# A change to a kernel

A Trainium2 kernel in raw Bass. Each change is traced through the code before it is run; then its result is given, and at the end why.

## The inputs

From the reference program:

~~~python
kernel_name = 'mk_gnn_ffn_d2_gnn_r8_99e1e2'
~~~

The reference program's inputs, by name, type and shape:

~~~text
x: float32 [1250, 512]
src: int32 [20000]
dst: int32 [20000]
L0_gnn_W: float32 [512, 1536]
L0_ffn_gate_w: float32 [512, 8]
L0_ffn_w1: float32 [8, 512, 256]
L0_ffn_w2: float32 [8, 256, 256]
L0_ffn_w3: float32 [8, 256, 512]
L0_ffn_n1: float32 [8, 256]
L0_ffn_n2: float32 [8, 256]
L1_gnn_W: float32 [512, 512]
L1_gnn_b: float32 [512]
L1_gnn_gamma: float32 [512]
L1_gnn_beta: float32 [512]
L1_ffn_w_gating: float32 [512, 6]
L1_ffn_gamma: float32 [512]
L1_ffn_w1: float32 [6, 512, 256]
L1_ffn_w2: float32 [6, 256, 512]
~~~

## The kernel

This version passes the check below. Parts that the changes do not touch are left out, as marked.

~~~python
# ... lines 1 to 3 stand in the diff
F32 = mybir.dt.float32
BF16 = mybir.dt.bfloat16
I32 = mybir.dt.int32
U32 = mybir.dt.uint32
U16 = mybir.dt.uint16
ALU = mybir.AluOpType
ACT = mybir.ActivationFunctionType
X_AXIS = mybir.AxisListType.X
N, E = 1250, 20000
P, T = 125, 10
D, C = 512, 4
HEADS, DH = 8, 64
EP, ET = 125, 160
HALF = N // 2
SHIFT = 12
# ... lines 19 to 26 stand in the diff
E1, H1 = 6, 256
MT1 = (N + E1 * (TM - 1)) // TM
LANES = 3
LN_EPS, RMS_EPS, GATE_EPS = 1e-5, 1e-6, 1e-9
assert E == EP * ET and N == P * T and MT0 % LANES == 0 and MT1 % LANES == 0
assert WIN * EP < 2 ** SHIFT and GEN_WIN * EP < 2 ** SHIFT and ET % GEN_WIN == 0
PIECES = ((0, 512), (512, 1024), (1024, N))
TPIECES = ((0, 4), (4, 8), (8, 10))
KPIECES = ((0, 417), (417, 834), (834, N))
# ... lines 36 to 41 left out
def above_zero(eng, sem, value):
    if not (isinstance(value, int) and value <= 0):
        eng.wait_ge(sem, value)
def gnn_moe_kernel(nc, x, src, dst, L0_gnn_W, L0_ffn_gate_w, L0_ffn_w1, L0_ffn_w2, L0_ffn_w3,
# ... lines 46 to 50 left out
    slots1_d = nc.dram_tensor("slots1_d", (MT1 * TM, D), F32).ap()
    made0_d = nc.dram_tensor("made0_d", (MT0 * TM, D), F32).ap()
    made1_d = nc.dram_tensor("made1_d", (MT1 * TM, D), F32).ap()
    with ExitStack() as ctx:
        def sb(name, shape, dt=F32):
            return ctx.enter_context(nc.sbuf_tensor(name, shape, dt))
        def sem(name):
            return ctx.enter_context(nc.semaphore(name))
        X = sb("X", [P, T, D])
        XN = sb("XN", [P, T, D])
        XT = sb("XT", [128, C, N])
        R_W = sb("R_W", [128, 6144])
        R_B = sb("R_B", [128, 22500])
        R_A = sb("R_A", [128, 7680])
        Wqkv = R_W[:, :].rearrange("p (c n) -> p c n", c=C)
        QT = R_B[:, 0:5000].rearrange("p (j n) -> p j n", j=4)
        KT = R_B[:, 5000:10000].rearrange("p (j n) -> p j n", j=4)
        LNB = [R_B[0:P, 10000 + 1250 * b:10000 + 1250 * b + N] for b in range(2)]
# ... lines 69 to 95 stand in the diff
        N1B = R_W[:, 0:2048]
        N2B = R_W[:, 2048:4096]
        WG = R_W[:, 4096:6144].rearrange("p (c n) -> p c n", c=C)
        def lane(off, n):
            return [R_A[:, 2560 * k + off:2560 * k + off + n] for k in range(LANES)]
        def ring(off, width, n):
            return [R_A[:, off + width * k:off + width * k + width] for k in range(n)]
# ... lines 103 to 107 left out
        CS_A = XT[0:P, :, :]
        CS_B = XN[:, :, :].rearrange("p i d -> p (i d)")[:, 0:C * N].rearrange("p (i n) -> p i n", i=C)
        CS_C = R_B[0:P, 10000:10000 + (T - 2 * C) * N].rearrange("p (i n) -> p i n", i=T - 2 * C)
        counts_of = [part[:, i, :] for part, n in ((CS_A, C), (CS_B, C), (CS_C, T - 2 * C)) for i in range(n)]
        HS = [R_B[0:P, 12544 + D * i:12544 + D * i + D] for i in range(T)]
        BIAS, GAMMA, BETA = (R_B[:, 6144 + 512 * k:6656 + 512 * k] for k in range(3))
        AGT = R_A[:, 0:C * N].rearrange("p (c n) -> p c n", c=C)
        HG = [R_B[0:P, 18688 + D * k:18688 + D * k + D] for k in range(3)]
        XM = [R_W[0:P, D * i:D * i + D] for i in range(8)] + [R_B[0:P, 20224 + D * k:20224 + D * k + D] for k in range(2)]
        W1B = R_B[:, 0:6144].rearrange("p (e n) -> p e n", e=E1)
        GAM1 = R_B[:, 7680:8192]
        W2B = R_B[:, 12544:18688].rearrange("p (e n) -> p e n", e=E1)
        rows = [R_A[0:P, D * n:D * n + D] if n < 12 else R_B[0:P, D * (n - 12):D * (n - 12) + D]
# ... lines 121 to 126 stand in the diff
        spans = sb("spans", [T, 8])
        ctl_f = sb("ctl_f", [1, 32])
        ctl = sb("ctl", [1, 32], I32)
# ... lines 130 to 142 left out
        before = sb("before", [128, 128])
# ... lines 144 to 151 left out
        mask = R_A[0:P, 7160:7400].rearrange("p (a b c) -> p a b c", a=3, b=10)
        place = R_A[0:128, 7400:7480].rearrange("p (a b) -> p a b", a=10)
        cnt = sb("cnt", [128, 5, 8])
        cnt_i = sb("cnt_i", [128, 8], I32)
        owner = R_B[0:1, 12288:12288 + 8 * MT0].rearrange("p (t e) -> p t e", e=8)
        owner_f = sb("owner_f", [1, MT0])
        owner_i = sb("owner_i", [1, MT0], I32)
        slot_f = sb("slot_f", [P, 2, T])
        slot = sb("slot", [P, 2, T], I32)
        gates = sb("gates", [P, 4, T])
        sq = [R_B[:, 12544 + H0 * k:12544 + H0 * k + H0] for k in range(LANES)]
        ssum = sb("ssum", [128, LANES])
        rms = sb("rms", [128, LANES])
        ps = ctx.enter_context(nc.psum_tensor("ps", [128, 8 * 512], F32))
        def bank(b, rows=128, cols=512, off=0):
            return ps[0:rows, 512 * b + off:512 * b + off + cols]
        normed = [XN[:, i, :] for i in range(T)]
# ... lines 169 to 176 stand in the diff
            gate_in w1e_in w2e_in w3e_in nrm_in log_made mask_made rank_made gen_fold
            slot_made gate_step gate_exp rows_out xs_in0 xs_in1 xs_in2 xs_turned xs_moved h1_made g1_made
            ss_made rms_made n1_made h1_turned h1_moved h2_made g2_made ss2_made
# ... lines 180 to 188 left out
        def S(n):
            return s[n]
# ... lines 191 to 195 left out
        G0 = MT0 // LANES
        @block.sync
        def _(sp):
# ... lines 199 to 207 stand in the diff
            def store_counts(b):
# ... lines 209 to 215 stand in the diff
                store_counts(b)
            def load_logs(i):
                if i > 1:
                    sp.wait_ge(S("z_made"), 6 * PAIRS * (i - 1))
                sp.dma_start(LNB[i % 2], logs_d[i * P:i * P + P, :]).then_inc(logs_in[i % 2], 16)
            sp.wait_ge(S("logs_out"), 16 * T)
# ... lines 222 to 227 stand in the diff
                sp.dma_start(count_rows[i % 5], counts_d[i * P:i * P + P, :]).then_inc(count_rows_in[i % 5], 16)
            load_logs(2)
            load_logs(3)
# ... lines 231 to 246 left out
            def mix_loads(slots, made, groups, ins, turned, outs, moved, meanwhile=None):
                def load(t, k, wait):
                    if wait is not None:
                        sp.wait_ge(turned, wait)
                    sp.dma_start(xs[k][:, :], slots[bass.ds(t * TM, TM), :]).then_inc(ins[k], 16)
                def store(t, k, g):
                    sp.wait_ge(moved, g * LANES + k + 1)
                    sp.dma_start(made[bass.ds(t * TM, TM), :], ys[k][:, :]).then_inc(outs[k], 16)
# ... lines 255 to 266 left out
            sp.wait_ge(S("counts_out"), 16 * T)
# ... lines 268 to 289 left out
            sp.dma_start(CS_C, counts_d[2 * C * P:N, :].rearrange("(i p) d -> p i d", p=P)).then_inc(S("counts_in2"), 16)
# ... lines 291 to 306 left out
            for i in range(T):
                sp.wait_ge(S("x_stored"), i + 1)
                sp.dma_start(out[P * i:P * i + P, :], X[:, i, :]).then_inc(S("out_done"), 16)
            sp.wait_ge(S("out_done"), 16 * T)
            sp.wait_ge(S("zeros_out"), 32)
        @block.tensor
        def _(pe):
            pe.wait_ge(S("consts"), 1)
            pe.wait_ge(S("idx_step"), 5)
            for k in range(3):
                for r in range(2):
                    ins = pe.transpose(bank(6, EP, 80, (2 * k + r) * 80), idx_f[:, k, EP * r:EP * r + EP],
                                       ident[0:80, 0:80])
            ins.then_inc(S("idx_turned"), 1)
            pe.wait_ge(S("diag_made"), 4)
            pe.matmul(bank(7, T, 320), ones[0:80, 0:T], span_diag.rearrange("p k q -> p (k q)"),
                      start=True, stop=True).then_inc(S("span_sums"), 1)
            pe.wait_ge(S("span_step"), 8)
            for k in range(2):
                ins = pe.matmul(bank(7, 1, T, 320 + 16 * k), spans[:, 6 + k:7 + k], ident[0:T, 0:T],
                                start=True, stop=True)
# ... lines 328 to 382 stand in the diff
                    ins = pe.matmul(bank(2, P, n_exp, 8 * i), XT[:, c, i * P:i * P + P],
                                    gate_w[:, c, 0:n_exp], start=c == 0, stop=c == C - 1,
                                    skip_group_check=True)
                return ins
            def row_turner(made0, n0, source, n_exp=0):
                def turn_row(i):
                    pe.wait_ge(S("xn_made"), made0 + i + 1)
                    above_zero(pe, S("xt_moved"), n0 + i - 1 if i > 1 else n0)
                    for c in range(C):
                        ins = pe.transpose(bank(i % 2, 128, P, c * P), source[i][:, c * 128:c * 128 + 128],
                                           ident[0:P, 0:P])
                    ins.then_inc(S("xt_turned"), 1)
                    if n_exp and i:
                        pe.wait_ge(S("xt_moved"), n0 + i)
                        route(i - 1, n_exp)
                return turn_row
            def turn_rows(made0, n0, source, n_exp=0):
# ... lines 400 to 427 stand in the diff
                if n < 0:
                    return
                u, b = n // BLOCKS, n % BLOCKS
# ... lines 431 to 434 left out
            def scores(u, thirds):
                i, j = u // PAIRS, u % PAIRS
                for t in thirds:
                    a, z = KPIECES[t]
                    g = 3 * u + t
                    for h in range(2):
                        r = DH * h
                        above_zero(pe, S("z_made"), 2 * (g - 2) + h + 1 if g > 1 else 0)
                        pe.matmul(bank(2 * h + g % 2, P, z - a), QT[r:r + DH, j, i * P:i * P + P],
                                  KT[r:r + DH, j, a:z], start=True, stop=True).then_inc(S("s_made"), 1)
# ... lines 445 to 467 left out
            def turn_output(u):
                pe.wait_ge(S("ot_moved"), u + 1)
                above_zero(pe, S("x_added"), 2 * u)
                pe.transpose(bank(7, P, 128, 256), OT[u % 2], ident[:, :]).then_inc(S("ot_turned"), 1)
# ... lines 472 to 484 left out
            def rank(mask_sem, mask_v, m, made):
                pe.wait_ge(mask_sem, mask_v)
                pe.matmul(bank(3, P, 8 * T), before[0:P, 0:P], m, start=True, stop=True)
                pe.matmul(bank(3, 128, 8 * T, 128), ones[0:P, :], m, start=True, stop=True,
                          skip_group_check=True).then_inc(made, 1)
            pe.wait_ge(S("gate_in"), 16)
            turn_rows(T, T, normed, E0)
            pe.wait_ge(S("xt_moved"), 2 * T)
# ... lines 493 to 496 left out
            def turn_lane(k, bk, source, n, turned, rows_=TM):
# ... lines 498 to 500 left out
                ins.then_inc(turned, 1)
# ... lines 502 to 543 left out
            def third_product(t):
                pe.wait_ge(S("h2_moved"), t + 1)
                above_zero(pe, S("y_moved"), t - 1)
                product(6 + t % 2, norm2T[t % 2], W3E, expert[t], 2, D).then_inc(S("y_made"), 1)
# ... lines 548 to 600 left out
            pe.wait_ge(S("xt_moved"), 3 * T)
# ... lines 602 to 606 left out
            def mix1(g, guard):
# ... lines 608 to 621 left out
                for k in lanes_:
                    pe.wait_ge(S("gg_moved"), g * LANES + k + 1)
                    expert_product(k, 2 * k + 1, hT[k], W2B, e[k], 2, D, S("yy_made"))
            mix1(0, False)
            with pe.Fori(1, MT1 // LANES) as g:
                mix1(g, True)
        @block.scalar
# ... lines 629 to 674 stand in the diff
                    act.wait_ge(S("xt_turned"), n0 + i + 1)
                    act.activation(XT[:, :, i * P:i * P + P],
                                   bank(i % 2, 128, C * P).rearrange("p (c n) -> p c n", c=C), ACT.Copy)\
                       .then_inc(S("xt_moved"), 1)
                return move_row
            def move_rows(n0):
# ... lines 681 to 696 stand in the diff
                               scale=-1.0, accum_out=den[:, 2 * (u % 2) + h:2 * (u % 2) + h + 1])\
                   .then_inc(S("p_made"), 1)
            def move_block(u, b):
                act.wait_ge(S("p_turned"), BLOCKS * u + b + 1)
                above_zero(act, S("o_made"), u - 1)
                act.activation(PT[u % 2][:, 4 * b:4 * b + 4, :],
                               bank(4 + ring_at(u, b) % 3, P, 4 * P).rearrange("p (i n) -> p i n", n=P),
                               ACT.Copy).then_inc(S("pt_moved_a"), 1)
            def move_output(u):
                act.wait_ge(S("o_made"), u + 1)
                above_zero(act, S("ot_turned"), u - 1)
                act.activation(OT[u % 2], bank(7, 128, P), ACT.Copy).then_inc(S("ot_moved"), 1)
# ... lines 709 to 723 left out
            def move_tile(t):
                act.wait_ge(S("xs_turned"), t + 1)
                above_zero(act, S("h1_made"), t - 1)
                act.activation(rowsAT[t % 2], bank(t % 2), ACT.Copy).then_inc(S("xs_moved"), 1)
# ... lines 728 to 731 left out
            def move_first(t):
                act.wait_ge(S("h1_turned"), t + 1)
                above_zero(act, S("h2_made"), t - 1)
                act.activation(norm1T[t % 2], bank(3, 128, 256), ACT.Copy).then_inc(S("h1_moved"), 1)
# ... lines 736 to 739 left out
            def move_second(t):
                act.wait_ge(S("h2_turned"), t + 1)
                above_zero(act, S("y_made"), t - 1)
                act.activation(norm2T[t % 2], bank(5, 128, 256), ACT.Copy).then_inc(S("h2_moved"), 1)
# ... lines 744 to 779 left out
            def mix1(g):
                lanes_ = range(LANES)
                for k in lanes_:
                    act.wait_ge(S("z_turned"), g * LANES + k + 1)
                    act.activation(xsT[k], bank(2 * k), ACT.Copy).then_inc(S("z_moved"), 1)
# ... lines 785 to 787 left out
                for k in lanes_:
                    act.wait_ge(S("gg_turned"), g * LANES + k + 1)
                    act.activation(hT[k], bank(2 * k, 128, 256), ACT.Copy).then_inc(S("gg_moved"), 1)
            with act.Fori(0, MT1 // LANES) as g:
                mix1(g)
        @block.gpsimd
        def _(pool):
            c = [0]
            def link(ins):
                c[0] += 1
                ins.then_inc(S("pool_chain"), 1)
                pool.wait_ge(S("pool_chain"), c[0])
            pool.memset(zero_rows, 0.0).then_inc(S("zero_made"), 1)
# ... lines 801 to 806 stand in the diff
            pool.iota(iota_dst, [[1, P]], base=0, channel_multiplier=0)
            pool.iota(iota8[:, :], [[1, 8]], base=0, channel_multiplier=0, allow_small_or_imprecise_dtypes=True)
            pool.iota(iotaT[:, :], [[1, MT0]], base=0, channel_multiplier=0, allow_small_or_imprecise_dtypes=True)
            pool.iota(span_tmp[:, 0, :], [[1, 2], [2, 80]], base=0, channel_multiplier=0,
                      allow_small_or_imprecise_dtypes=True)
            pool.iota(span_tmp[:, 1, :], [[1, 2], [2, 80]], base=int(BIG), channel_multiplier=0,
# ... lines 813 to 817 left out
            pool.affine_select(out=ident[:, :], in_=ident[:, :], compare_op=ALU.not_equal, fill=1.0, base=0,
                               pattern=[[-1, 128]], channel_multiplier=1).then_inc(S("consts"), 1)
            def rstd_all(waited, n, eps, made):
                pool.wait_ge(waited, n)
# ... lines 822 to 827 stand in the diff
            pool.wait_ge(S("xn_made"), 2 * T)
            for k in range(K0):
                for i in range(T):
                    pool.indirect_dma_start(slots0_d, bass.IndirectOffsetOnAxis(ap=slot[:, k, i:i + 1], axis=0),
                                            XN[:, i, :], None).then_inc(S("rows_out"), 16)
# ... lines 833 to 848 left out
            def rstd_tile(waited, n, i, scale, made):
# ... lines 850 to 854 left out
                else:
                    link(pool.tensor_tensor(r, r, half_pow[0:P, 0:1], ALU.pow))
                    pool.tensor_tensor(r, r, scale, ALU.mult).then_inc(made, 1)
# ... lines 858 to 880 left out
            for i in range(T):
                pool.indirect_dma_start(slots1_d, bass.IndirectOffsetOnAxis(ap=slot[:, 0, i:i + 1], axis=0),
                                        XN[:, i, :], None).then_inc(S("rows1_out"), 16)
# ... lines 884 to 891 left out
        def _(dve):
            c = [0]
            def link(ins):
                c[0] += 1
                ins.then_inc(S("dve_chain"), 1)
                dve.wait_ge(S("dve_chain"), c[0])
            dve.wait_ge(S("edges_in"), 32)
            dve.tensor_copy(idx_f[:, 0, :], raw_idx[:, 0, :]).then_inc(S("idx_step"), 1)
            dve.tensor_copy(src_f, raw_idx[:, 1, :]).then_inc(S("idx_step"), 1)
            dve.wait_ge(S("idx_step"), 2)
            dve.tensor_scalar(upper, src_f, float(HALF), None, ALU.is_ge).then_inc(S("idx_step"), 1)
# ... lines 903 to 933 left out
            step(dve.tensor_scalar(spans[:, 7:8], spans[:, 4:5], float(WIN - 1), None, ALU.is_le), 8)
# ... lines 935 to 937 left out
            dve.tensor_copy(ctl[:, 0:T + 1], ctl_f[:, 0:T + 1]).then_inc(S("ctl_ready"), 1)
            def row_stats(source, i):
                link(dve.bn_stats(stats[0:P, i, :], source[:, i, :]))
                dve.bn_aggr(mv[0:P, i, :], stats[0:P, i, :]).then_inc(S("ln_stat"), 1)
            def layer_norm_stats(source):
                for i in range(T):
                    row_stats(source, i)
            def layer_norm_rows(n, source, scale=None):
                dve.wait_ge(S("ln_rstd"), n)
                for i in range(T):
                    if scale is None:
                        dve.tensor_scalar(XN[:, i, :], source[:, i, :], mv[0:P, i, 0:1], rstd[0:P, i:i + 1],
                                          ALU.subtract, ALU.mult).then_inc(S("xn_made"), 1)
                    else:
# ... lines 952 to 960 stand in the diff
                dve.wait_ge(source_sem, source_n)
                above_zero(dve, S("ct_made"), b)
# ... lines 963 to 1016 stand in the diff
                            ins.then_inc(S("gen_fold"), 1)
                            dve.wait_ge(S("gen_fold"), gs + n)
                        gstep(dve.tensor_copy(packed, ps[0:P, 0:HALF]), 1)
                        gstep(dve.tensor_scalar(unpacked[:, 0:HALF], packed, 2 ** SHIFT - 1, None, ALU.bitwise_and), 2)
                        gstep(dve.tensor_scalar(unpacked[:, HALF:N], packed, SHIFT, None, ALU.logical_shift_right), 3)
                        if w == 0:
                            dve.tensor_copy(sumCT, unpacked).then_inc(S("gen_fold"), 1)
                        else:
                            dve.tensor_tensor(sumCT, sumCT, unpacked, ALU.add).then_inc(S("gen_fold"), 1)
                        dve.wait_ge(S("gen_fold"), gs + 4)
                        if w < NW - 1:
# ... lines 1028 to 1043 stand in the diff
                g = 3 * u + t
                if t == 0:
                    if j == 0:
                        dve.wait_ge(logs_in[i % 2], 16 * (i // 2) + 16)
                    above_zero(dve, S("p_turned"), BLOCKS * (u - 1))
                    above_zero(dve, S("rden_made"), 2 * (u - 1))
                for h in range(2):
# ... lines 1051 to 1054 left out
                    dve.tensor_tensor_reduce(SC[u % 2][h][:, a:z], bank(2 * h + g % 2, P, z - a), LNB[i % 2][:, a:z],
                                             -1.0, least if t else 3.0e38, ALU.add, ALU.min, least)\
                       .then_inc(S("z_made"), 1)
            def move_block(u, b):
                dve.wait_ge(S("p_turned"), BLOCKS * u + b + 1)
                above_zero(dve, S("o_made"), u - 1)
# ... lines 1061 to 1063 left out
            def inverse_den(u):
# ... lines 1065 to 1069 left out
                dve.scalar_tensor_tensor(rden[:, two], neg_max[:, two], -0.1 * NEG, rden[:, two],
                                         ALU.is_lt, ALU.mult).then_inc(S("rden_made"), 1)
            def add_output(u):
# ... lines 1073 to 1075 left out
                for h in range(2):
                    xa = X[:, i, (2 * j + h) * DH:(2 * j + h) * DH + DH]
                    dve.scalar_tensor_tensor(xa, bank(7, P, DH, 256 + h * DH),
                                             rden[:, 2 * (u % 2) + h:2 * (u % 2) + h + 1], xa,
                                             ALU.mult, ALU.add).then_inc(S("x_added"), 1)
# ... lines 1081 to 1084 left out
            dve.wait_ge(S("counts_out"), 16 * T)
# ... lines 1086 to 1123 left out
            for k in range(K0):
                dve.tensor_tensor(mask[:, k, :, :], iota_b, pick[:, :, k:k + 1].to_broadcast([P, T, 8]),
                                  ALU.is_equal).then_inc(S("mask_made"), 1)
# ... lines 1127 to 1133 left out
            def slots_of(masks, tiles, experts, made):
# ... lines 1135 to 1158 left out
                dve.tensor_copy(owner_i[:, 0:tiles], owner_f[:, 0:tiles]).then_inc(made, 1)
# ... lines 1160 to 1170 left out
            def first_norm(t):
                dve.wait_ge(S("rms_made"), t + 1)
                above_zero(dve, S("h1_turned"), t - 2)
                dve.scalar_tensor_tensor(norm1[t % 3], hid1[t % 2], rms[:, 0:1], N1B[:, bass.ds(hidden_of[t], H0)],
                                         ALU.mult, ALU.mult).then_inc(S("n1_made"), 1)
# ... lines 1176 to 1180 left out
            def second_norm(t):
                dve.wait_ge(S("rms2_made"), t + 1)
                above_zero(dve, S("h2_turned"), t - 1)
                dve.scalar_tensor_tensor(norm2[t % 2], hid2[t % 2], rms[:, 1:2], N2B[:, bass.ds(hidden_of[t], H0)],
                                         ALU.mult, ALU.mult).then_inc(S("h2_scaled"), 1)
                dve.wait_ge(S("h2_scaled"), t + 1)
                dve.wait_ge(S("n1_made"), t + 1)
                dve.tensor_tensor(norm2[t % 2], norm2[t % 2], norm1[t % 3], ALU.add).then_inc(S("n2_made"), 1)
# ... lines 1189 to 1203 left out
            def add_rows(i, n, gate, nth):
                dve.scalar_tensor_tensor(X[:, i, :], rows[n], gate, X[:, i, :],
                                         ALU.mult, ALU.add).then_inc(S("rows_added"), 1)
                dve.wait_ge(S("rows_added"), nth)
            def rows_over_root(i):
                dve.wait_ge(S("ln_rstd"), 2 + i + 1)
                dve.tensor_scalar(HS[i], X[:, i, :], mv[0:P, i, 0:1], rstd[0:P, i:i + 1],
                                  ALU.subtract, ALU.mult).then_inc(S("hs_made"), 1)
# ... lines 1212 to 1221 left out
            def add_bias(j):
                dve.wait_ge(S("hg_made"), j + 1)
                dve.scalar_tensor_tensor(HG[j % 3], bank(4 + j % 4, P), inv_in[:, j:j + 1], BIAS[0:P, :],
                                         ALU.mult, ALU.add).then_inc(S("hg_biased"), 1)
# ... lines 1226 to 1228 left out
            def scale_shift(j):
# ... lines 1230 to 1233 left out
                dve.scalar_tensor_tensor(HG[j % 3], HG[j % 3], rstd[0:P, j:j + 1], BETA[0:P, :],
                                         ALU.mult, ALU.add).then_inc(S("hg_shift"), 1)
# ... lines 1236 to 1239 left out
            def unit_rows(j):
                dve.wait_ge(S("ln_rstd"), 2 + T + j + 1)
                dve.tensor_scalar(XM[j], X[:, j, :], mv[0:P, j, 0:1], rstd[0:P, j:j + 1],
                                  ALU.subtract, ALU.mult).then_inc(S("xn_made"), 1)
            def scaled_rows(j):
                dve.wait_ge(S("unit_rms"), j + 1)
                dve.wait_ge(S("xn_made"), 2 * T + j + 1)
# ... lines 1247 to 1249 left out
                dve.scalar_tensor_tensor(XN[:, j, :], XM[j], inv_out[:, j:j + 1], GAM1[0:P, :],
                                         ALU.mult, ALU.mult).then_inc(S("xg_made"), 1)
# ... lines 1252 to 1271 left out
            dve.tensor_tensor(mask[:, 0, :, :], iota_b, pick[:, :, 0:1].to_broadcast([P, T, 8]),
                              ALU.is_equal).then_inc(S("log1_top"), 1)
# ... lines 1274 to 1299 left out
            for i in range(T):
                dve.wait_ge(rows_in[i], 16 * (K0 + 1))
                add_rows(i, i, gates[:, 0, i:i + 1], K0 * T + i + 1)
                dve.nop().then_inc(S("x_stored"), 1)
# ... lines 1304 to 1324 left out
~~~

## The check

Each version is built for the chip and then run in the instruction-level simulator with its race detector on. The run must end, and the outputs must be finite and agree with the reference within bounds. A version can fail by a data race, a semaphore race, a deadlock, NaN or inf, wrong values, a read of memory that it has not written, or a refusal by the build. The simulator fills memory that was never written with NaN and refuses most reads of bytes that still belong to an earlier tile.

## Change 1, to the kernel above

~~~diff
--- before.py
+++ after.py
@@ -1,3 +1,4 @@
+import math
 from contextlib import ExitStack
 import concourse.bass as bass
 from concourse import mybir
@@ -19,8 +20,11 @@
 WIN = 20
 GEN_WIN = 32
 GROUP = 4
+SLOTS = 8
+PER_BLOCK = 3
 NEG = -1.0e30
 BIG = 10000.0
+FAR = 1.0e28
 TM = 128
 E0, H0, K0 = 8, 256, 2
 MT0 = (K0 * N + E0 * (TM - 1)) // TM
@@ -69,27 +73,25 @@
         SC = [[R_A[0:P, 1250 * (2 * b + h):1250 * (2 * b + h) + N] for h in range(2)] for b in range(2)]
         PT = [R_W[0:P, 2 * N * b:2 * N * b + 2 * N].rearrange("p (j n) -> p j n", j=2 * T) for b in range(2)]
         OT = [R_W[:, 4 * N + P * b:4 * N + P * b + P] for b in range(2)]
-        oh_src = R_B[0:EP, 0:GROUP * HALF // 2].bitcast(BF16).rearrange("p (g n) -> p g n", g=GROUP)
-        oh_dst = R_B[0:EP, 1250:1250 + GROUP * P // 2].bitcast(BF16).rearrange("p (g n) -> p g n", g=GROUP)
-        iota_src = R_B[0:EP, 1500:1500 + 314].bitcast(U16)[:, 0:HALF]
-        iota_dst = R_B[0:EP, 1820:1820 + 64].bitcast(U16)[:, 0:P]
-        raw_idx = R_B[0:80, 2000:2500].bitcast(I32).rearrange("p (k e) -> p k e", k=2)
-        idx_f = R_B[0:80, 2500:3250].rearrange("p (k e) -> p k e", k=3)
-        src_f = R_B[0:80, 3250:3500]
-        upper = R_B[0:80, 3500:3750]
-        span_diag = R_B[0:80, 3750:4070].rearrange("p (k q) -> p k q", k=4)
-        span_tmp = R_B[0:T, 4100:4100 + 5 * ET].rearrange("p (k t) -> p k t", k=5)
+        oh_src = R_B[0:EP, 10000:10000 + SLOTS * HALF // 2].bitcast(BF16).rearrange("p (g n) -> p g n", g=SLOTS)
+        oh_dst = R_B[0:EP, 12500:12500 + SLOTS * P // 2].bitcast(BF16).rearrange("p (g n) -> p g n", g=SLOTS)
+        iota_src = R_B[0:EP, 13000:13000 + 314].bitcast(U16)[:, 0:HALF]
+        iota_dst = R_B[0:EP, 13320:13320 + 64].bitcast(U16)[:, 0:P]
+        raw_idx = R_B[0:80, 13400:13900].bitcast(I32).rearrange("p (k e) -> p k e", k=2)
+        idx_f = R_B[0:80, 13900:14650].rearrange("p (k e) -> p k e", k=3)
+        src_f = R_B[0:80, 14650:14900]
+        upper = R_B[0:80, 14900:15150]
+        span_diag = R_B[0:80, 15150:15470].rearrange("p (k q) -> p k q", k=4)
+        span_tmp = R_B[0:T, 15500:15500 + 5 * ET].rearrange("p (k t) -> p k t", k=5)
         packed = R_A[0:P, 0:HALF].bitcast(I32)
         unpacked = R_A[0:P, 650:650 + N].bitcast(I32)
         CT = R_A[0:P, 1900:1900 + N]
-        lnCT = R_A[0:P, 3150:3150 + N]
-        penalty = R_A[0:P, 4400:4400 + N]
         stage = R_A[0:P, 5650:5650 + N].rearrange("p (i n) -> p i n", i=T)
-        idxT = R_B[0:EP, 6300:6300 + 3 * ET].rearrange("p (k t) -> p k t", k=3)
-        win = R_B[0:EP, 6800:6800 + 3 * GEN_WIN].rearrange("p (k t) -> p k t", k=3)
-        zero_rows = R_B[:, 7000:7512]
-        ln_stage = R_B[0:P, 12500:12500 + N].rearrange("p (i n) -> p i n", i=T)
-        sumCT = R_B[0:P, 5000:5000 + N]
+        idxT = R_B[0:EP, 16300:16300 + 3 * ET].rearrange("p (k t) -> p k t", k=3)
+        win = R_B[0:EP, 16800:16800 + 3 * GEN_WIN].rearrange("p (k t) -> p k t", k=3)
+        zero_rows = R_B[:, 17000:17512]
+        ln_stage = R_B[0:P, 17600:17600 + N].rearrange("p (i n) -> p i n", i=T)
+        sumCT = R_B[0:P, 18900:18900 + N]
         W1E = R_B[:, 0:8192].rearrange("p (e n) -> p e n", e=E0)
         W2E = R_B[:, 8192:12288].rearrange("p (e n) -> p e n", e=E0)
         W3E = R_B[:, 14308:22500].rearrange("p (e n) -> p e n", e=E0)
@@ -121,6 +123,7 @@
                 for n in range(K0 * T)]
         count_rows = [R_B[0:P, 14308 + N * k:14308 + N * k + N] for k in range(5)]
         ident = sb("ident", [128, 128])
+        tiny = sb("tiny", [128, 1])
         zeros_b = sb("zeros_b", [1, 640], BF16)
         tile_off = sb("tile_off", [128, T])
         bounds = sb("bounds", [80, 4])
@@ -169,8 +172,8 @@
         names = """x_in edges_in w_in wg_in consts zero_made zeros_out
             idx_step idx_turned span_step diag_made span_sums ctl_sums ctl_ready
             win_made hot slots_free gen_win gen_hot gen_free gen_step
-            packed_out unpacked_out ct_made max_made pen_made ln_made lnct_made
-            ct_turned lnct_turned ct_moved lnct_moved counts_out
+            packed_out unpacked_out ct_made ln_made ln_masked
+            ct_turned ct_moved counts_out
             dve_chain ln_stat ln_rstd xn_made xt_turned xt_moved v_turned v_moved
             qk_made qk_moved s_made z_made p_made p_turned pt_moved_a pt_moved_v o_made ot_moved ot_turned
             rden_made x_added x_stored
@@ -199,9 +202,11 @@
             sp.dma_start(raw_idx[:, 0, :], dst.rearrange("(q e) -> q e", q=80)).then_inc(S("edges_in"), 16)
             sp.dma_start(raw_idx[:, 1, :], src.rearrange("(q e) -> q e", q=80)).then_inc(S("edges_in"), 16)
             sp.dma_start(X[:, :, :], x.rearrange("(i p) d -> p i d", p=P)).then_inc(S("x_in"), 16)
+            sp.wait_ge(S("x_in"), 16)
             sp.dma_start(Wqkv, L0_gnn_W.rearrange("(c p) n -> p c n", c=C)).then_inc(S("w_in"), 16)
             sp.dma_start(gate_w[:, :, :], L0_ffn_gate_w.rearrange("(c p) n -> p c n", c=C)).then_inc(S("gate_in"), 16)
             sp.wait_ge(S("zero_made"), 1)
+            sp.wait_ge(S("w_in"), 16)
             for d, n in ((slots0_d, MT0), (slots1_d, MT1)):
                 sp.dma_start(d.rearrange("(t p) d -> p t d", p=TM),
                              zero_rows.unsqueeze(1).to_broadcast([TM, n, D])).then_inc(S("zeros_out"), 16)
@@ -209,7 +214,7 @@
                 sp.wait_ge(S("ct_moved"), 3 * b + 3)
                 sp.dma_start(counts_d[:, bass.ds(b * P, P)].rearrange("(i p) d -> p i d", p=P),
                              stage).then_inc(S("counts_out"), 16)
-                sp.wait_ge(S("lnct_moved"), 3 * b + 3)
+                sp.wait_ge(S("ln_masked"), b + 1)
                 sp.dma_start(logs_d[:, bass.ds(b * P, P)].rearrange("(i p) d -> p i d", p=P),
                              ln_stage).then_inc(S("logs_out"), 16)
             with sp.Fori(0, T) as b:
@@ -222,6 +227,7 @@
             load_logs(0)
             load_logs(1)
             sp.wait_ge(S("counts_out"), 16 * T)
+            sp.wait_ge(S("zeros_out"), 32)
             for i in range(T):
                 if i > 4:
                     sp.wait_ge(S("deg_out_made"), i - 4)
@@ -328,55 +334,89 @@
             ins.then_inc(S("ctl_sums"), 1)
             pe.wait_ge(S("ctl_ready"), 1)
             all_hold = pe.value_load(ctl[0:1, T:T + 1], min_val=0, max_val=1)
-            def count_group(g0, buf, hot, free, first=False, last=False):
+            def count_tile(k, first, last):
+                pe.matmul(bank(0, P, 512), oh_dst[:, k, :], oh_src[:, k, 0:512], start=first, stop=last,
+                          skip_group_check=True)
+                return pe.matmul(bank(1, P, HALF - 512), oh_dst[:, k, :], oh_src[:, k, 512:HALF],
+                                 start=first, stop=last, skip_group_check=True)
+            def turn_counts(b):
+                pe.wait_ge(S("ct_made"), b + 1)
+                above_zero(pe, S("ct_moved"), 3 * b)
+                for q, (a, z) in enumerate(TPIECES):
+                    for i in range(a, z):
+                        ins = pe.transpose(bank(2 + q, P, P, (i - a) * P), CT[:, i * P:i * P + P], ident[0:P, 0:P])
+                    ins.then_inc(S("ct_turned"), 1)
+            def turn_normed(i):
+                pe.wait_ge(S("xn_made"), i + 1)
+                above_zero(pe, S("xt_moved"), i - 1)
+                for c in range(C):
+                    ins = pe.transpose(bank(5 + i % 2, 128, P, c * P), XN[:, i, c * 128:c * 128 + 128],
+                                       ident[0:P, 0:P])
+                ins.then_inc(S("xt_turned"), 1)
+            def project_qk(n):
+                part, j, (a, z) = 1 - n // 12, n // 3 % 4, PIECES[n % 3]
+                if n == 0:
+                    pe.wait_ge(S("w_in"), 16)
+                    pe.wait_ge(S("xt_moved"), T)
+                above_zero(pe, S("qk_moved"), n - 2)
+                for c in range(C):
+                    w = part * D + j * 128
+                    ins = pe.matmul(bank(5 + n % 3, 128, z - a), Wqkv[:, c, w:w + 128], XT[:, c, a:z],
+                                    start=c == 0, stop=c == C - 1)
+                ins.then_inc(S("qk_made"), 1)
+            def project_v(i):
+                if i == 0:
+                    pe.wait_ge(S("qk_moved"), 24)
+                above_zero(pe, S("v_moved"), i - 1)
+                for c in range(C):
+                    ins = pe.matmul(bank(5 + i % 2, P), XT[:, c, i * P:i * P + P], Wqkv[:, c, 2 * D:3 * D],
+                                    start=c == 0, stop=c == C - 1)
+                ins.then_inc(S("v_turned"), 1)
+            def fast_window(b):
+                above_zero(pe, S("packed_out"), b)
+                for k in range(WIN):
+                    n = b * WIN + k
+                    pe.wait_ge(S("hot"), n + 1)
+                    count_tile(n % SLOTS, k == 0, k == WIN - 1).then_inc(S("slots_free"), 1)
+            def general_group(g0, first=False, last=False):
                 for k in range(GROUP):
-                    pe.wait_ge(hot, g0 + k + 1)
-                    a, z = first and k == 0, last and k == GROUP - 1
-                    pe.matmul(bank(2 * buf, P, 512), oh_dst[:, k, :], oh_src[:, k, 0:512], start=a, stop=z,
-                              skip_group_check=True)
-                    pe.matmul(bank(2 * buf + 1, P, HALF - 512), oh_dst[:, k, :], oh_src[:, k, 512:HALF],
-                              start=a, stop=z, skip_group_check=True).then_inc(free, 1)
-            def count_window(g0, tiles, buf, *sems):
-                count_group(g0, buf, *sems, first=True)
-                with pe.Fori(1, tiles // GROUP - 1) as k:
-                    count_group(g0 + k * GROUP, buf, *sems)
-                count_group(g0 + (tiles - GROUP), buf, *sems, last=True)
-            def turn_counts(b):
-                for sourced, source, turned, moved in ((S("ct_made"), CT, S("ct_turned"), S("ct_moved")),
-                                                       (S("lnct_made"), lnCT, S("lnct_turned"), S("lnct_moved"))):
-                    pe.wait_ge(sourced, b + 1)
-                    if source is CT:
-                        above_zero(pe, S("lnct_moved"), 3 * b)
-                    else:
-                        pe.wait_ge(S("ct_moved"), 3 * b + 3)
-                    for q, (a, z) in enumerate(TPIECES):
-                        for i in range(a, z):
-                            ins = pe.transpose(bank(4 + q, P, P, (i - a) * P), source[:, i * P:i * P + P],
-                                               ident[0:P, 0:P])
-                        ins.then_inc(turned, 1)
-            def fast_block(b, buf, after):
-                above_zero(pe, S("packed_out"), b - 1)
-                count_window(b * WIN, WIN, buf, S("hot"), S("slots_free"))
-                if after is not None:
-                    turn_counts(after)
+                    pe.wait_ge(S("gen_hot"), g0 + k + 1)
+                    count_tile(k, first and k == 0, last and k == GROUP - 1).then_inc(S("gen_free"), 1)
             with pe.If(all_hold):
-                pe.nop().then_inc(S("slots_free"), GROUP)
-                fast_block(0, 0, None)
-                fast_block(1, 1, 0)
-                with pe.Fori(2, T, 2) as b:
-                    fast_block(b, 0, b - 1)
-                    fast_block(b + 1, 1, b)
+                pe.nop().then_inc(S("slots_free"), SLOTS)
+                fast_window(0)
+                for i in range(T):
+                    turn_normed(i)
+                for b in range(1, T):
+                    for n in range(PER_BLOCK * (b - 1), min(PER_BLOCK * b, 24)):
+                        project_qk(n)
+                    fast_window(b)
+                    turn_counts(b - 1)
+                project_v(0)
+                project_v(1)
                 turn_counts(T - 1)
+                for i in range(2, T):
+                    project_v(i)
             with pe.Else():
                 pe.nop().then_inc(S("gen_free"), GROUP)
                 def general_block(b):
                     for w in range(ET // GEN_WIN):
                         above_zero(pe, S("gen_step"), b * (ET // GEN_WIN) + w)
-                        count_window(b * ET + w * GEN_WIN, GEN_WIN, 0, S("gen_hot"), S("gen_free"))
+                        g0 = b * ET + w * GEN_WIN
+                        general_group(g0, first=True)
+                        with pe.Fori(1, GEN_WIN // GROUP - 1) as k:
+                            general_group(g0 + k * GROUP)
+                        general_group(g0 + (GEN_WIN - GROUP), last=True)
                     turn_counts(b)
                 general_block(0)
                 with pe.Fori(1, T) as b:
                     general_block(b)
+                for i in range(T):
+                    turn_normed(i)
+                for n in range(24):
+                    project_qk(n)
+                for i in range(T):
+                    project_v(i)
             pe.end_ifs()
             def route(i, n_exp):
                 for c in range(C):
@@ -400,28 +440,7 @@
                 turn_row = row_turner(made0, n0, source, n_exp)
                 for i in range(T):
                     turn_row(i)
-            pe.wait_ge(S("w_in"), 16)
-            pe.wait_ge(S("packed_out"), T)
-            turn_rows(0, 0, normed)
-            pe.wait_ge(S("xt_moved"), T)
-            pe.wait_ge(S("lnct_moved"), 3 * T)
-            n = 0
-            for part in (1, 0):
-                for j in range(4):
-                    for q, (a, z) in enumerate(PIECES):
-                        above_zero(pe, S("qk_moved"), n - 3)
-                        for c in range(C):
-                            w = part * D + j * 128
-                            ins = pe.matmul(bank(2 + n % 4, 128, z - a), Wqkv[:, c, w:w + 128], XT[:, c, a:z],
-                                            start=c == 0, stop=c == C - 1)
-                        ins.then_inc(S("qk_made"), 1)
-                        n += 1
-            for i in range(T):
-                above_zero(pe, S("v_moved"), i - 1)
-                for c in range(C):
-                    ins = pe.matmul(bank(i % 2, P), XT[:, c, i * P:i * P + P], Wqkv[:, c, 2 * D:3 * D],
-                                    start=c == 0, stop=c == C - 1)
-                ins.then_inc(S("v_turned"), 1)
+            pe.wait_ge(S("ct_moved"), 3 * T)
             pe.wait_ge(S("v_moved"), T)
             pe.wait_ge(S("qk_moved"), 24)
             def release_ring(n):
@@ -629,46 +648,61 @@
         def _(act):
             act.wait_ge(S("ctl_ready"), 1)
             all_hold = act.value_load(ctl[0:1, T:T + 1], min_val=0, max_val=1)
-            def move_packed(b, buf):
-                act.wait_ge(S("slots_free"), b * WIN + (WIN + GROUP))
+            def move_packed(b):
+                act.wait_ge(S("slots_free"), b * WIN + (WIN + SLOTS))
                 above_zero(act, S("unpacked_out"), b)
-                act.activation(packed, ps[0:P, 1024 * buf:1024 * buf + HALF], ACT.Copy)\
-                   .then_inc(S("packed_out"), 1)
-            def counts_and_logs(b):
+                act.activation(packed, ps[0:P, 0:HALF], ACT.Copy).then_inc(S("packed_out"), 1)
+            def copy_counts(b):
                 act.wait_ge(S("unpacked_out"), b + 1)
-                above_zero(act, S("lnct_turned"), 3 * b)
+                above_zero(act, S("ct_turned"), 3 * b)
                 act.activation(CT, unpacked, ACT.Copy, accum_out=deg_in[:, bass.ds(b, 1)])\
                    .then_inc(S("ct_made"), 1)
-                act.wait_ge(S("max_made"), b + 1)
-                act.activation(lnCT, lnCT, ACT.Ln).then_inc(S("ln_made"), 1)
+            def counts_and_logs(b):
                 above_zero(act, S("counts_out"), b * 16)
                 for q, (a, z) in enumerate(TPIECES):
                     act.wait_ge(S("ct_turned"), 3 * b + q + 1)
                     act.activation(stage[:, a:z, :],
-                                   bank(4 + q, P, (z - a) * P).rearrange("p (i n) -> p i n", n=P), ACT.Copy)\
+                                   bank(2 + q, P, (z - a) * P).rearrange("p (i n) -> p i n", n=P), ACT.Copy)\
                        .then_inc(S("ct_moved"), 1)
                 above_zero(act, S("logs_out"), b * 16)
-                for q, (a, z) in enumerate(TPIECES):
-                    act.wait_ge(S("lnct_turned"), 3 * b + q + 1)
-                    act.activation(ln_stage[:, a:z, :],
-                                   bank(4 + q, P, (z - a) * P).rearrange("p (i n) -> p i n", n=P), ACT.Copy)\
-                       .then_inc(S("lnct_moved"), 1)
+                act.wait_ge(S("ct_moved"), 3 * b + 3)
+                act.activation(ln_stage, stage, ACT.Ln, bias=tiny[0:P, :], scale=math.e).then_inc(S("ln_made"), 1)
+            def move_normed(i):
+                act.wait_ge(S("xt_turned"), i + 1)
+                act.activation(XT[:, :, i * P:i * P + P],
+                               bank(5 + i % 2, 128, C * P).rearrange("p (c n) -> p c n", c=C), ACT.Copy)\
+                   .then_inc(S("xt_moved"), 1)
+            def move_qk(n):
+                part, j, (a, z) = 1 - n // 12, n // 3 % 4, PIECES[n % 3]
+                act.wait_ge(S("qk_made"), n + 1)
+                act.activation((KT if part else QT)[:, j, a:z], bank(5 + n % 3, 128, z - a), ACT.Copy,
+                               scale=1.0 if part else DH ** -0.5).then_inc(S("qk_moved"), 1)
             with act.If(all_hold):
-                move_packed(0, 0)
-                counts_and_logs(0)
-                move_packed(1, 1)
-                with act.Fori(2, T, 2) as b:
+                move_packed(0)
+                for i in range(T):
+                    move_normed(i)
+                for b in range(1, T):
+                    pieces = range(PER_BLOCK * (b - 1), min(PER_BLOCK * b, 24))
+                    for n in pieces[:1]:
+                        move_qk(n)
+                    copy_counts(b - 1)
+                    for n in pieces[1:]:
+                        move_qk(n)
+                    move_packed(b)
                     counts_and_logs(b - 1)
-                    move_packed(b, 0)
-                    counts_and_logs(b)
-                    move_packed(b + 1, 1)
+                copy_counts(T - 1)
                 counts_and_logs(T - 1)
             with act.Else():
+                copy_counts(0)
                 counts_and_logs(0)
                 with act.Fori(1, T) as b:
+                    copy_counts(b)
                     counts_and_logs(b)
                 act.wait_ge(S("gen_free"), T * ET + GROUP)
-                act.nop().then_inc(S("packed_out"), T)
+                for i in range(T):
+                    move_normed(i)
+                for n in range(24):
+                    move_qk(n)
             act.end_ifs()
             def row_mover(n0):
                 def move_row(i):
@@ -681,16 +715,6 @@
                 move_row = row_mover(n0)
                 for i in range(T):
                     move_row(i)
-            move_rows(0)
-            act.wait_ge(S("zeros_out"), 32)
-            n = 0
-            for part in (1, 0):
-                for j in range(4):
-                    for q, (a, z) in enumerate(PIECES):
-                        act.wait_ge(S("qk_made"), n + 1)
-                        act.activation((KT if part else QT)[:, j, a:z], bank(2 + n % 4, 128, z - a), ACT.Copy,
-                                       scale=1.0 if part else DH ** -0.5).then_inc(S("qk_moved"), 1)
-                        n += 1
             def exponential(u, h):
                 act.wait_ge(S("z_made"), 6 * u + 5 + h)
                 act.activation(SC[u % 2][h], SC[u % 2][h], ACT.Exp, bias=neg_max[:, 2 * (u % 2) + h:2 * (u % 2) + h + 1],
@@ -801,6 +825,7 @@
             pool.memset(ident[:, :], 0.0)
             pool.memset(ones[:, :], 1.0)
             pool.memset(half_pow[:, :], -0.5)
+            pool.memset(tiny[:, :], 1.0e-30)
             link(pool.iota(tile_off[:, :], [[P, T]], base=0, channel_multiplier=0,
                            allow_small_or_imprecise_dtypes=True))
             pool.iota(iota_src, [[1, HALF]], base=0, channel_multiplier=0)
@@ -822,6 +847,10 @@
                 link(pool.tensor_scalar(rstd[0:P, :], mv[0:P, :, 1], 1.0, eps, ALU.mult, ALU.add))
                 pool.tensor_tensor(rstd[0:P, :], rstd[0:P, :], half_pow[0:P, :], ALU.pow).then_inc(made, 1)
             rstd_all(S("ln_stat"), T, LN_EPS, S("ln_rstd"))
+            for b in range(T):
+                pool.wait_ge(S("ln_made"), b + 1)
+                pool.scalar_tensor_tensor(ln_stage, ln_stage, FAR, ln_stage, ALU.mult, ALU.min)\
+                    .then_inc(S("ln_masked"), 1)
             rstd_all(S("ln_stat"), 2 * T, LN_EPS, S("ln_rstd"))
             pool.wait_ge(S("slot_made"), 1)
             pool.wait_ge(S("zeros_out"), 32)
@@ -952,9 +981,6 @@
                         link(dve.tensor_scalar(XN[:, i, :], source[:, i, :], mv[0:P, i, 0:1], rstd[0:P, i:i + 1],
                                                ALU.subtract, ALU.mult))
                         scale(i)
-            dve.wait_ge(S("x_in"), 16)
-            layer_norm_stats(X)
-            layer_norm_rows(1, X)
             dve.wait_ge(S("ctl_ready"), 1)
             all_hold = dve.value_load(ctl[0:1, T:T + 1], min_val=0, max_val=1)
             def unpack(b, source_sem, source_n):
@@ -963,54 +989,51 @@
                 dve.tensor_scalar(unpacked[:, 0:HALF], packed, 2 ** SHIFT - 1, None, ALU.bitwise_and)
                 dve.tensor_scalar(unpacked[:, HALF:N], packed, SHIFT, None, ALU.logical_shift_right)\
                    .then_inc(S("unpacked_out"), 1)
-            def floor_one(b):
-                dve.wait_ge(S("ct_made"), b + 1)
-                dve.tensor_scalar(lnCT, CT, 1.0, None, ALU.max).then_inc(S("max_made"), 1)
-                dve.tensor_scalar(penalty, CT, 0.5, NEG, ALU.is_lt, ALU.mult).then_inc(S("pen_made"), 1)
-            def log_counts(b):
-                dve.wait_ge(S("ln_made"), b + 1)
-                dve.wait_ge(S("pen_made"), b + 1)
-                dve.tensor_tensor(lnCT, lnCT, penalty, ALU.add).then_inc(S("lnct_made"), 1)
-            def hot_group(g0, w0, hot, free):
-                for k in range(GROUP):
-                    dve.wait_ge(free, g0 + k + 1)
-                    dve.tensor_scalar(oh_dst[:, k, :], iota_dst, win[:, 0, w0 + k:w0 + k + 1], None, ALU.is_equal)
-                    dve.tensor_scalar(oh_src[:, k, :], iota_src, win[:, 1, w0 + k:w0 + k + 1],
-                                      win[:, 2, w0 + k:w0 + k + 1], ALU.is_equal, ALU.mult).then_inc(hot, 1)
+            def hot_tile(slot, w):
+                dve.tensor_scalar(oh_dst[:, slot, :], iota_dst, win[:, 0, w:w + 1], None, ALU.is_equal)
+                return dve.tensor_scalar(oh_src[:, slot, :], iota_src, win[:, 1, w:w + 1], win[:, 2, w:w + 1],
+                                         ALU.is_equal, ALU.mult)
             def make_window(b, start, tiles, made, n):
                 off = tile_off[0:EP, bass.ds(b, 1)] if not isinstance(b, int) else tile_off[0:EP, b:b + 1]
                 dve.tensor_scalar(win[:, 0, 0:tiles], idxT[:, 0, bass.ds(start, tiles)], off, None, ALU.subtract)
                 dve.tensor_copy(win[:, 1:3, 0:tiles], idxT[:, 1:3, bass.ds(start, tiles)]).then_inc(made, 1)
                 dve.wait_ge(made, n)
-            def fast_block(b, after):
-                start = dve.value_load(ctl[0:1, bass.ds(b, 1)], min_val=0, max_val=ET - WIN)
+            def hot_tiles(b, first, last):
+                for k in range(first, last):
+                    n = b * WIN + k
+                    dve.wait_ge(S("slots_free"), n + 1)
+                    hot_tile(n % SLOTS, k).then_inc(S("hot"), 1)
+            def open_window(b):
+                start = dve.value_load(ctl[0:1, b:b + 1], min_val=0, max_val=ET - WIN)
                 above_zero(dve, S("hot"), b * WIN)
                 make_window(b, start, WIN, S("win_made"), b + 1)
-                for w0 in range(0, WIN, GROUP):
-                    hot_group(b * WIN + w0, w0, S("hot"), S("slots_free"))
-                    if after is not None and w0 == 0:
-                        unpack(after, S("packed_out"), after + 1)
-                    if after is not None and w0 == 8:
-                        floor_one(after)
-                    if after is not None and w0 == 16:
-                        log_counts(after)
             with dve.If(all_hold):
-                fast_block(0, None)
-                fast_block(1, 0)
-                with dve.Fori(2, T) as b:
-                    fast_block(b, b - 1)
+                open_window(0)
+                hot_tiles(0, 0, SLOTS)
+                dve.wait_ge(S("x_in"), 16)
+                layer_norm_stats(X)
+                hot_tiles(0, SLOTS, WIN)
+                layer_norm_rows(1, X)
+                for b in range(1, T):
+                    open_window(b)
+                    hot_tiles(b, 0, SLOTS)
+                    unpack(b - 1, S("packed_out"), b)
+                    hot_tiles(b, SLOTS, WIN)
                 unpack(T - 1, S("packed_out"), T)
-                floor_one(T - 1)
-                log_counts(T - 1)
             with dve.Else():
                 NW = ET // GEN_WIN
+                dve.wait_ge(S("x_in"), 16)
+                layer_norm_stats(X)
+                layer_norm_rows(1, X)
                 with dve.Fori(0, T) as b:
                     for w in range(NW):
                         if w:
                             dve.wait_ge(S("gen_hot"), b * ET + w * GEN_WIN)
                         make_window(b, w * GEN_WIN, GEN_WIN, S("gen_win"), b * NW + w + 1)
                         for w0 in range(0, GEN_WIN, GROUP):
-                            hot_group(b * ET + w * GEN_WIN + w0, w0, S("gen_hot"), S("gen_free"))
+                            for k in range(GROUP):
+                                dve.wait_ge(S("gen_free"), b * ET + w * GEN_WIN + (w0 + k + 1))
+                                hot_tile(k, w0 + k).then_inc(S("gen_hot"), 1)
                         dve.wait_ge(S("gen_free"), b * ET + w * GEN_WIN + (GEN_WIN + GROUP))
                         gs = b * (4 * NW) + 4 * w
                         def gstep(ins, n):
@@ -1028,16 +1051,14 @@
                             dve.nop().then_inc(S("gen_step"), 1)
                     dve.tensor_copy(unpacked, sumCT).then_inc(S("unpacked_out"), 1)
                     dve.nop().then_inc(S("gen_step"), 1)
-                    floor_one(b)
-                    log_counts(b)
-                    dve.wait_ge(S("lnct_turned"), 3 * b + 3)
+                    dve.wait_ge(S("ct_made"), b + 1)
             dve.end_ifs()
             for i in range(T):
                 dve.wait_ge(S("v_turned"), i + 1)
                 if i == 0:
                     dve.wait_ge(S("xt_turned"), T)
-                dve.tensor_copy(XN[:, i, :], bank(i % 2, P)).then_inc(S("v_moved"), 1)
-            dve.wait_ge(S("lnct_moved"), 3 * T)
+                dve.tensor_copy(XN[:, i, :], bank(5 + i % 2, P)).then_inc(S("v_moved"), 1)
+            dve.wait_ge(S("ct_turned"), 3 * T)
             def negate_scores(u, t):
                 i, j = u // PAIRS, u % PAIRS
                 a, z = KPIECES[t]
~~~

### Trace

1. Hunks in order.
   - Constants: SLOTS 8, PER_BLOCK 3, FAR 1e28.
   - Scratch views move up in R_B (10000 to 20150). `lnCT` and `penalty` go.
   - `tiny` [128,1] is added.
   - Semaphores: `max_made pen_made lnct_made lnct_turned lnct_moved` go and `ln_masked` comes.
   - SP: waits on x_in, w_in, ln_masked and zeros_out.
   - PE: eight-slot windows in banks 0/1 in the If arm; count transposes in banks 2-4 and normed/QK/V in banks 5-7, inside both branches.
   - ACT: matching moves, with Ln on `stage`.
   - Pool: memset of `tiny` and a masking loop.
   - DVE: layer norm moves from before the branch into both arms; one-hot tiles are reorganised.

2. R_B layout. `oh_src` spans 10000 to 12500 (8*625/2 = 2500), `oh_dst` ends at 13000, iotas at 13314 and 13384, raw/idx/src/upper at 15150, span_diag at 15470, span_tmp at 16300, idxT at 16780, win at 16896, zero_rows at 17512, ln_stage at 18850, sumCT at 20150. No pair overlaps. QT/KT occupy 0:10000, now free, so early `move_qk` hits nothing. LNB (10000:12500) is loaded after `sp.wait_ge(S("logs_out"), 16 * T)`, which follows every window's matmuls. count_rows (14308:20558) covers zero_rows; the added `sp.wait_ge(S("zeros_out"), 32)` closes that.

3. Fast slots. Can tile 8 overwrite slot 0 while it is being read? The nop gives slots_free = 8; n = 8 waits for 9, so matmul 0 has finished. n = 100 waits for 101, so 93 matmuls are done and tile 92, the prior user of slot 4, is among them. n = 199 waits for 200, meaning 192 done, tile 191 included. `move_packed(b)` waits for 20b + 28, all 20b + 20 matmuls. `above_zero(pe, S("packed_out"), b)` guards banks 0/1 before the next window.

4. PE against ACT in the fast arm. b = 1: PE does QK 0..2, window 1 and turn 0. ACT does move 0, copy_counts(0), moves 1 and 2, packed 1, counts 0. copy_counts(0) needs DVE's unpack(0), which follows tiles 20..27; tile 27 needs slots_free 28, met by window 0. Middle b = 5: QK 12..14; n = 14 waits for qk_moved 12, all from earlier trips. b = 8 gives 21..23; b = 9 gives none. Then V 0 and V 1 need only qk_moved 24, and turn 9 needs ct_made 10, which needs DVE's last unpack. V 2 waits for v_moved 1, made by DVE after its branch. No cycle here.

5. PSUM. QK n = 3 reuses bank 5 after qk_moved 1. QK 0 follows xt_moved 10. V 0 follows qk_moved 24. Attention's banks are covered by ct_moved 30, v_moved 10 and qk_moved 24. No bank conflict is found.

6. Logs. Zero count gives ln(1e-30), about -69.1; times 1e28 that is -6.9e29, and `min` keeps it. A count of 1 gives 1.0 and min(1e28, 1) = 1. The uniform +1 cancels in softmax. For an empty row neg_max is about 6.9e29, above the 1e29 threshold, so `is_lt` still zeroes it. `tiny` is written before `consts`, which PE waits for before anything leading to ctl_ready, and ACT waits for ctl_ready. ln_stage passes Ln, then Pool by ln_made, then SP by ln_masked, and ACT waits for logs_out 16*b before reuse. `stage` of b+1 is written after ct_turned, which follows ct_made, an ACT increment issued after Ln(b); the Trainium skill's ScalarE page calls that queue strict FIFO. Pool's operands are in SBUF, which its access rules allow.

7. The moved layer norm. `row_stats` contains `link(dve.bn_stats(stats[0:P, i, :], source[:, i, :]))`. `link` does `c[0] += 1`, adds one to dve_chain, then `dve.wait_ge(S("dve_chain"), c[0])`. `c` is a Python counter that advances while code is emitted, whereas dve_chain advances only where the instruction executes. Is `layer_norm_stats(X)` emitted more than once for one execution? Yes: once under `dve.If(all_hold)` and once under `dve.Else()`. Call the count before the branch c0.
   - If arm: ten links wait for c0+1 .. c0+10.
   - Else arm: ten links wait for c0+11 .. c0+20.
   
   Neither arm restores c[0], and both arms stand whole in the diff apart from an unchanged stretch that has `gstep`. `link` itself is unchanged.

8. Run with the If arm: its ten waits are met and dve_chain ends at c0+10. The next link after `dve.end_ifs()` is emitted with c0+21. Its own increment brings c0+11, and DVE waits there for ever, since only DVE's own links raise this semaphore. Run with the Else arm: the first bn_stats brings c0+1 while the wait asks for c0+11, an immediate stop. In the old code the call stood before the branch, so count and semaphore agreed.

9. Is there a later link? Pool's printed second `rstd_all(S("ln_stat"), 2 * T, ...)` needs ten more ln_stat increments, and `row_stats` is the printed source of them, with its link. The call lies among lines left out. `unit_rows` also waits for ln_rstd 2 + T + j + 1, so more statistics follow. If those lines emit no ln_stat increment by another route, a link is reached after the branch.

10. Else arm otherwise: gen_free starts at GROUP, slots 0..3, and `dve.wait_ge(S("ct_made"), b + 1)` protects unpacked. PE's turn_normed follows the blocks, with matching ACT moves. Nothing here precedes the stop in step 8.

11. Weighing. Layout, slots, banks and the log formula hold. The dve_chain mismatch is certain on every schedule: with the fast arm DVE stops at the first link of the next statistics; with the general arm it stops at once. Pool, PE, ACT and SP then wait behind DVE, in the fast arm Pool for ln_stat 20. The forecast is a deadlock.

Verdict before the run: it deadlocks (chance of passing: 4 in 100).

### Result

The version was refused by the build.

~~~text
ValueError: I-10450: Engine Pool is invalid for TensorScalarPtr instruction. Must be DVE. A scalar_tensor_tensor runs only on the Vector engine (DVE), and the compiler refuses the program. Use nc.vector.scalar_tensor_tensor
  line 1343, in kernel: gnn_moe_kernel(nc, *args)
  line 817, in gnn_moe_kernel: @block.gpsimd
  line 852, in _: pool.scalar_tensor_tensor(ln_stage, ln_stage, FAR, ln_stage, ALU.mult, ALU.min)\
~~~

## Trying a fix

The build refuses `pool.scalar_tensor_tensor(ln_stage, ln_stage, FAR, ln_stage, ALU.mult, ALU.min)`: I-10450 says that Engine Pool is invalid for a TensorScalarPtr instruction, which must be DVE. The change's masking loop set it off. Pool can do the same work as `tensor_scalar` and `tensor_tensor`, which the printed `rstd_all` and `rstd_tile` already use there. The product needs its own [P, N] scratch; R_A 3150 to 4400, given up by `lnCT`, serves. min(x, 0) * FAR added to x leaves every x >= 1 alone and sends -69.1 to about -6.9e29. The first instruction must finish before the second, so it takes `link`. Moving the mask to DVE would alter both arms. The refusal also hid step 7's fault: the T links emitted in the If arm advance `c[0]` again in the Else arm, so the count must be rewound by T there.

~~~diff
--- before.py
+++ after.py
@@ -87,4 +87,5 @@
         unpacked = R_A[0:P, 650:650 + N].bitcast(I32)
         CT = R_A[0:P, 1900:1900 + N]
+        far_logs = R_A[0:P, 3150:3150 + N].rearrange("p (i n) -> p i n", i=T)
         stage = R_A[0:P, 5650:5650 + N].rearrange("p (i n) -> p i n", i=T)
         idxT = R_B[0:EP, 16300:16300 + 3 * ET].rearrange("p (k t) -> p k t", k=3)
@@ -850,6 +851,6 @@
             for b in range(T):
                 pool.wait_ge(S("ln_made"), b + 1)
-                pool.scalar_tensor_tensor(ln_stage, ln_stage, FAR, ln_stage, ALU.mult, ALU.min)\
-                    .then_inc(S("ln_masked"), 1)
+                link(pool.tensor_scalar(far_logs, ln_stage, 0.0, FAR, ALU.min, ALU.mult))
+                pool.tensor_tensor(ln_stage, ln_stage, far_logs, ALU.add).then_inc(S("ln_masked"), 1)
             rstd_all(S("ln_stat"), 2 * T, LN_EPS, S("ln_rstd"))
             pool.wait_ge(S("slot_made"), 1)
@@ -1023,4 +1024,5 @@
             with dve.Else():
                 NW = ET // GEN_WIN
+                c[0] -= T
                 dve.wait_ge(S("x_in"), 16)
                 layer_norm_stats(X)
~~~

Both Pool instructions have forms that Pool already builds. `far_logs` is rewritten only after the next `ln_made`, which follows `logs_out` and so the previous `ln_masked`; attention's `SC` writes follow `logs_in`. Either arm now leaves `dve_chain` and `c[0]` equal. The risks are `ALU.min` on Pool, a left-out use of the scratch columns, and a further fault in the large reordering that the build refusal hid. Passing is more likely than not. Chance of passing: 70 in 100.

The patched version passed the check.

The run confirms that the build accepts both Pool instructions, `ALU.min` included, and that the patched version passes the check; it was not run on a chip. The patch cures the refusal and keeps the mask on Pool, at the price of a second instruction and a scratch in the columns that `lnCT` left. `c[0] -= T` cures the count mismatch by the code, but no run tested that hunk alone. `all_hold` has one value in a run, so the passing run executed only one arm of the branch, and the printed text does not show which; for the other arm the cure rests on the code alone.

## Why change 1 failed

The deciding rule comes from the build's message: a `scalar_tensor_tensor` runs only on DVE. It is raised while the Pool block is emitted, so no order of events or value matters. Before the change the mask was DVE's own, `tensor_tensor(lnCT, lnCT, penalty, ALU.add)`, and no Pool instruction was involved.

The second fault rests on the code alone: a Python counter that follows a semaphore must agree with it in whichever arm executes, so each arm must start from the count before the branch and both arms must end at the same count. The old call stood before the branch, so it was emitted once for one execution.

On a chip. The build refuses this version, so no program exists and nothing reaches a chip.

The trace in hindsight. Step 6 went wrong: "Pool's operands are in SBUF, which its access rules allow." It tested the operands' memory and assumed that the instruction itself was legal on Pool. The printed code offered a warning, though no proof: every printed `scalar_tensor_tensor` in the earlier kernel is a `dve.` call, while Pool's printed arithmetic uses `tensor_scalar` and `tensor_tensor`.

Step 6 also leaned on a strict FIFO queue to order Ln's read of `stage` before its rewrite, and cited the ScalarE page for it; the statement stands on the Trainium skill's TensorE and PSUM pages, which call ScalarE's queue strict FIFO. The patched version keeps that same order and passed the check, so this was not the fault.

Steps 7 and 8 named a second fault, and by the code their counts hold. No run showed it by itself, since the build stopped first. In the patched version both arms end at c0+10. Step 11 ranked this run-time stop first, although a build refusal precedes it.

To carry over. When a change moves arithmetic from DVE to Pool, check that the instruction itself is allowed on Pool as well as where its operands lie: `scalar_tensor_tensor` is DVE only, while this kernel's `tensor_scalar` and `tensor_tensor` build there.
